# A change to a kernel

A Trainium2 kernel in raw Bass. Each change is traced through the code before it is run; then its result is given, and at the end why.

## The inputs

From the reference program:

~~~python
kernel_name = 'mk_audio_tower_d1_tok_audfeat768_r4_b19ad9'
~~~

The reference program's inputs, by name, type and shape:

~~~text
x: float32 [32, 125, 192]
L0_tok_w: float32 [192, 1]
L0_tok_b: float32 [1]
L0_attn_w_qkv: float32 [576, 192]
L0_attn_b_qkv: float32 [576]
L0_attn_w_proj: float32 [192, 192]
L0_attn_b_proj: float32 [192]
L0_attn_sw_qkv: float32 [576]
L0_attn_sw_proj: float32 [192]
L0_attn_s_a1: float32 [1]
L0_attn_s_attn: float32 [1]
L0_attn_s_a2: float32 [1]
L0_attn_s_a3: float32 [1]
L0_ffn_scale: float32 [192]
L0_ffn_gate_w: float32 [16, 192]
L0_ffn_gate_b: float32 [16]
L0_ffn_w1: float32 [16, 192, 384]
L0_ffn_b1: float32 [16, 384]
L0_ffn_w2: float32 [16, 192, 192]
L0_ffn_b2: float32 [16, 192]
~~~

## The kernel

This version passes the check below. Parts that the changes do not touch are left out, as marked.

~~~python
from contextlib import ExitStack
import numpy as np
import concourse.bass as bass
from concourse import mybir
ALU = mybir.AluOpType
ACT = mybir.ActivationFunctionType
AX = mybir.AxisListType.X
F32 = mybir.dt.float32
F16 = mybir.dt.float16
BF16 = mybir.dt.bfloat16
I8 = mybir.dt.int8
I16 = mybir.dt.int16
I32 = mybir.dt.int32
U16 = mybir.dt.uint16
B, N, C = 32, 125, 192
KEEP = 88
H, DH = 12, 16
E, FF = 16, 192
T = B * KEEP
TT = T // 128
NQ = B // 4
NT = 3 * NQ
MAIN = 96
TAIL = 32
HC = 3
CA, CB = 128, C - 128
XS = 16.0
WS = 64.0
# ... lines 29 to 34 left out
def audio_tower(nc, x, tok_w, tok_b, w_qkv, b_qkv, w_proj, b_proj, sw_qkv, sw_proj, s_a1, s_attn,
                s_a2, s_a3, ffn_scale, gate_w, gate_b, w1, b1, w2, b2, out):
    ctx = ExitStack()
    with ctx:
        def sb(name, shape, dt):
            return ctx.enter_context(nc.sbuf_tensor(name, shape, dt))
# ... lines 41 to 62 left out
        qk8 = carve([6, 384], I8, 1)
        qT = [carve([HC, 384], BF16, 2) for _ in range(2)]
        kT = [carve([HC, 384], BF16, 2) for _ in range(2)]
# ... lines 66 to 68 left out
        vq = [sb(f"vq{i}", [MAIN, 4, H, 32], BF16) for i in range(2)]
        xsel = sb("xsel", [128, NT, C], F32)
        w1s = sb("w1s", [128, 4, E, 2 * FF], F16)
# ... lines 72 to 77 stand in the diff
        S_w = sb("S_w", [128, H, KEEP], U16)
        S_g = sb("S_g", [128, H, KEEP], I16)
        S_rho = sb("S_rho", [128, H, KEEP], I16)
        S_pow = sb("S_pow", [128, H, KEEP], I16)
        S_sq = sb("S_sq", [128, H, KEEP], F32)
        S_e = sb("S_e", [128, H, KEEP], F32)
        S_ratio = sb("S_ratio", [128, H, KEEP], U16)
        S_rb = sb("S_rb", [128, H, KEEP], BF16)
        S_p = sb("S_p", [128, H, KEEP], I16)
# ... lines 87 to 94 left out
        WA = sb("WA", [128, 768 + C], F16)
        WD = sb("WD", [128, 768 + C], F16)
        WpT = sb("WpT", [128, HC, C], BF16)
        wtok = sb("wtok", [N, C], F32)
        idf = sb("idf", [128, 128], F32)
        idh = sb("idh", [128, 128], F16)
        idb = sb("idb", [128, 128], BF16)
        ones = sb("ones", [128, 128], F32)
        lower = sb("lower", [N, N], F32)
        iota = sb("iota", [N, MAIN], F32)
        score = sb("score", [N, B], F32)
        scoreb = sb("scoreb", [N, B], F32)
        rank = sb("rank", [N, B], F32)
        sc = sb("sc", [128, 8], F32)
        inv = sb("inv", [128, 4], F32)
# ... lines 110 to 115 stand in the diff
        isw_n = sb("isw_n", [MAIN, 8], F32)
        vA = sb("vA", [128, C], F32)
# ... lines 118 to 121 left out
        st6 = sb("st6", [128, 3, 6], F32)
        mv = sb("mv", [128, NT, 2], F32)
# ... lines 124 to 138 stand in the diff
        gsig = [carve([2, FF], F32, 4) for _ in range(2)]
        act_f = carve([2, FF], F32, 4)
        aw = [carve([2, 2 * FF], F16, 2) for _ in range(2)]
        aT = [carve([2, 384], F16, 2) for _ in range(2)]
# ... lines 143 to 150 left out
        flat = stage[:, :, :].rearrange("p a b -> p (a b)")
        offs = [0]
        def cut(width):
            offs[0] += TT * width
            return flat[:, offs[0] - TT * width:offs[0]].rearrange("p (t w) -> p t w", t=TT)
        gates, marked = cut(E + 8), cut(E + 8)
        best, keep4 = cut(8), cut(8)
# ... lines 158 to 164 stand in the diff
        pP = pb("pP", [128, 2, 1024], BF16)
        pO = pb("pO", [128, 512], F32)
        pX = pb("pX", [128, 512], F32)
        proj_ps = pP[:, 1, 512:896].bitcast(F32)
        s_all = pS[:, :, 0:HC * KEEP]
        u_all = S_u[:, :, :].rearrange("p (j c) m -> p j (c m)", j=4)
        xsel_ps = [pS[:, 2 * i:2 * i + 2, :].rearrange("p b (t c) -> p (b t) c", t=2)[:, 0:3, 0:C] for i in range(2)]
        bc_ps = [pO[:, 0:4 * N].rearrange("p (b n) -> p b n", b=4), pX[:, 0:4 * N].rearrange("p (b n) -> p b n", b=4)]
# ... lines 173 to 180 left out
        aT_ps = [b[:, 0:384].bitcast(F16).rearrange("p (e n) -> p e n", e=2) for b in (pX, pO)]
        sum_ps = [pP[:, i, :].bitcast(F32)[:, 0:C] for i in range(2)]
        names = """tok_loaded small_loaded pads_zeroed nat_loaded nat8 nat_wide zeroed wt_ps wt_done consts
            iota_ready masks_ready
            scored score_ready diag_ready bcast tied ranked picked gathered evac_x stat_a stat_b var1 root1 rstd1
            norm1 high1 low1 pool_steps xT_tail xr_filled xr_drained qk_cast v_8 v_cast
            scores_ready u_ready max_ready w_ready g_ready rho_ready pow_ready sq_ready e_ready
# ... lines 188 to 194 stand in the diff
            res_ready""".split()
        s = {n: sem(n) for n in names}
        x_loaded = [sem(f"x_loaded{i}") for i in range(4)]
        stage_loaded = [sem(f"stage_loaded{i}") for i in range(2)]
# ... lines 199 to 204 left out
        def low_halves(eng, pairs, full, done):
            eng.tensor_tensor(pairs[:, :, C:256], full[:, :, CA:C], pairs[:, :, CA:C], ALU.subtract).then_inc(done, 1)
            eng.tensor_tensor(pairs[:, :, 256:384], full[:, :, 0:CA], pairs[:, :, 0:CA], ALU.subtract).then_inc(done, 1)
# ... lines 208 to 225 left out
        def _(sp):
            def small(dst, src):
                sp.dma_start(dst, src, allow_slow_non_contiguous=True).then_inc(s["small_loaded"], 16)
            sp.dma_start(wtok[:, :], tok_w.rearrange("c o -> o c").partition_broadcast(N) if False else
                         tok_w.rearrange("c o -> (o c)").partition_broadcast(N)).then_inc(s["tok_loaded"], 16)
# ... lines 231 to 235 left out
            sp.dma_start(w_nat, w_qkv.rearrange("(j p) c -> p j c", p=MAIN)).then_inc(s["nat_loaded"], 16)
            sp.dma_start(wp_nat, w_proj.rearrange("(j p) c -> p j c", p=MAIN)).then_inc(s["nat_loaded"], 16)
# ... lines 238 to 244 left out
            sp.wait_ge(s["pads_zeroed"], 2)
            for j in range(4):
                for dst, src in ((qkA, sw_qkv), (qkB, b_qkv)):
                    small(dst[32 * j:32 * j + DH, :],
                          src[0:2 * C].rearrange("(c j d) -> j d c", j=4, d=DH)[j])
            sp.wait_ge(s["extra_zero"], 1)
            gT = gate_w.rearrange("e c -> c e")
            for dst, src in ((extra[:, 0:E], gT[0:CA]), (extra[0:CB, E:2 * E], gT[CA:C]),
                             (extra[64:64 + CB, E:2 * E], gT[CA:C]),
                             (extra[64:65, 2 * E:3 * E], gate_b.partition_broadcast(1)),
                             (extra[96:97, 2 * E:3 * E], gate_b.partition_broadcast(1)),
# ... lines 256 to 280 stand in the diff
                row = 4 * KEEP * q
                sp.dma_start(base_dram[row:row + 3 * KEEP].rearrange("(i p) c -> p i c", p=KEEP),
                             based[r][0:KEEP, :, :]).then_inc(base_saved[r], 16)
                row += 3 * KEEP
                sp.dma_start(base_dram[row:row + 64].rearrange("(i p) c -> p i c", p=TAIL),
                             based[r][MAIN:128, 0:2, :]).then_inc(base_saved[r], 16)
                sp.dma_start(base_dram[row + 64:row + KEEP],
                             based[r][MAIN:MAIN + KEEP - 64, 2, :]).then_inc(base_saved[r], 16)
            sp.wait_ge(s["tT_drained"], 2 * NT)
            sp.dma_start(tE[0:CB, :], tT[0:CB, 2, :]).then_inc(s["te_copied"], 16)
            for r in range(2):
                sp.wait_ge(base_saved[r], 48 * NQ // 2)
            def load_base(r, t):
                sp.dma_start(base_in[r], base_dram[bass.ts(t, 128), :]).then_inc(base_loaded[r], 16)
            def store(r, t, count):
                sp.wait_ge(s["res_ready"], count)
                sp.dma_start(out_rows[bass.ts(t, 128), :], res[r]).then_inc(out_stored[r], 16)
            for r in range(2):
                sp.sem_inc(out_stored[r], 16)
# ... lines 300 to 306 left out
            for r in range(2):
                sp.wait_ge(out_stored[r], 16 * TT // 2 + 16)
        @block.gpsimd
        def _(pool):
            pool.memset(qkA[:, :], 0.0).then_inc(s["pads_zeroed"], 1)
            pool.memset(qkB[:, :], 0.0).then_inc(s["pads_zeroed"], 1)
            pool.memset(extra[:, :], 0.0).then_inc(s["extra_zero"], 1)
            for t in (idf, idh, idb):
                pool.memset(t[:, :], 0.0).then_inc(s["iota_ready"], 1)
            pool.memset(ones[:, :], 1.0).then_inc(s["iota_ready"], 1)
            pool.memset(lower[:, :], 1.0).then_inc(s["iota_ready"], 1)
            pool.wait_ge(s["iota_ready"], 5)
            for t in (idf, idh, idb):
                pool.affine_select(out=t[:, :], in_=t[:, :], compare_op=ALU.not_equal, fill=1.0, base=0,
                                   pattern=[[-1, 128]], channel_multiplier=1).then_inc(s["masks_ready"], 1)
            pool.affine_select(out=lower[:, :], in_=lower[:, :], compare_op=ALU.is_gt, fill=0.0, base=0,
# ... lines 323 to 329 stand in the diff
            pool.tensor_copy(w_wide[:, :, 0:C], w_i8).then_inc(s["nat_wide"], 1)
            pool.tensor_copy(w_wide[:, :, C:256], w_i8[:, :, CA:C]).then_inc(s["nat_wide"], 1)
# ... lines 332 to 366 stand in the diff
                low_halves(pool, xw, xn, s["low1"])
# ... lines 368 to 384 stand in the diff
            cast_v(0, 0, 1)
            low_x(1)
            def slot(st, n, q):
                i, rn = st % 3, (st // 3 + 1) % 2
                if 2 <= st <= NT + 1:
                    pool.wait_ge(s["o8_ready"], n - 1)
                    if st >= 3:
# ... lines 392 to 397 stand in the diff
                    if i == 2:
                        cast_v(q + 1, rn, 0)
                        cast_v(q + 1, rn, 1)
                if i == 2 and st // 3 + 2 < NQ:
                    low_x(q + 2)
            tile_slots(pool, slot)
            for q in range(NQ):
# ... lines 405 to 415 stand in the diff
                               ALU.subtract).then_inc(s["fw_low"], 1)
        @block.scalar
        def _(act):
            act.wait_ge(s["zeroed"], 7)
            act.wait_ge(s["wt_ps"], 3)
            for dst, src in ((WA, wT_ps[0]), (WD, wT_ps[1])):
                act.activation(dst[:, 0:768].rearrange("p (g d) -> p g d", d=32)[:, :, 0:DH],
# ... lines 423 to 454 stand in the diff
                act.wait_ge(s["scores_ready"], n + 1)
                act.activation(u_all, s_all, ACT.Identity, scale=k(K_UQ)).then_inc(s["u_ready"], 1)
            act.wait_ge(s["consts"], 1)
            high_x(0)
            for c in range(6):
                quant_qk(0, c)
            high_x(1)
            quant_scores(0)
            def slot(st, n, q):
                i, nxt = st % 3, st // 3 + 1 < NQ
                if st < NT:
                    act.wait_ge(s["w_ready"], n + 1)
                    act.wait_ge(s["pow_ready"], n)
                    act.activation(S_g[:, :, :], S_w[:, :, :], ACT.Identity, scale=k(K_IX),
                                   bias=k(K_GB)).then_inc(s["g_ready"], 1)
# ... lines 470 to 473 left out
                if nxt and i == 1:
                    quant_qk(q + 1, 1)
                if 2 <= st <= NT + 1:
                    act.wait_ge(s["o_ready"], n - 1)
# ... lines 478 to 490 stand in the diff
                        act.wait_ge(s["o_ready"], n - 1)
                    act.activation(pTs[0:KEEP, 0:8, :].rearrange("p h n -> p (h n)"), pP[0:KEEP, 0, :],
                                   ACT.Copy).then_inc(s["pTs_ready"], 1)
                    act.wait_ge(s["pT_ready"], 2 * n)
                    act.activation(pTs[0:KEEP, 8:12, :].rearrange("p h n -> p (h n)"), pP[0:KEEP, 1, 0:512],
                                   ACT.Copy).then_inc(s["pTs_ready"], 1)
                if nxt and i == 1:
                    quant_qk(q + 1, 3)
# ... lines 499 to 504 stand in the diff
                if nxt and i == 1:
                    quant_qk(q + 1, 5)
                if st < NT:
                    act.wait_ge(s["ln_ready"], n + 1)
                    act.activation(S_sq[:, :, :], S_sq[:, :, :], ACT.Exp, scale=-1.0).then_inc(s["y_ready"], 1)
            tile_slots(act, slot)
            act.wait_ge(s["var2"], 1)
            act.activation(rs[:, 1, :], rs[:, 0, :], ACT.Sqrt).then_inc(s["root2"], 1)
            act.wait_ge(s["ssq2"], 1)
            act.activation(rs[:, 4, :], rs[:, 3, :], ACT.Sqrt).then_inc(s["root2"], 1)
            for q in range(NQ):
# ... lines 516 to 518 left out
                act.activation(tw[:, :, 0:C], ts_[:, :, :], ACT.Copy).then_inc(s["high2"], 1)
# ... lines 520 to 523 left out
            for col in (0, 64):
                act.activation(fwide[:, :, col:col + E], fw2[:, :, :], ACT.Copy).then_inc(s["fw_high"], 1)
            for g in range(3):
                act.wait_ge(s["fwT_filled"], g + 1)
                m = min(8, TT - 8 * g)
                act.activation(fwT[:, 1024 * g:1024 * g + 128 * m], fwT_psum[g][:, 0:128 * m],
                               ACT.Copy).then_inc(s["fwT_ready"], 1)
# ... lines 531 to 549 left out
        def _(dve):
            chain = [0]
            def link(ins):
                chain[0] += 1
                ins.then_inc(s["dve_chain"], 1)
                dve.wait_ge(s["dve_chain"], chain[0])
# ... lines 556 to 565 left out
            dve.tensor_scalar(scoreb[:, :], score[:, :], sc[0:N, 0:1], None, ALU.add).then_inc(s["score_ready"], 1)
# ... lines 567 to 569 left out
            for j in range(6):
                dve.tensor_scalar(w_i8[:, j, :], w_nat[:, j, :], isw_n[:, j:j + 1], None, ALU.mult).then_inc(s["nat8"], 1)
            for j in range(2):
                dve.tensor_scalar(wp_i8[:, j, :], wp_nat[:, j, :], isw_n[:, 6 + j:7 + j], None, ALU.mult).then_inc(s["nat8"], 1)
# ... lines 574 to 590 left out
            link(dve.tensor_tensor(k(K_KK), kf[:, 15:16], kf[:, 17:18], ALU.subtract))
            link(dve.scalar_tensor_tensor(kf[:, 18:19], sc[:, 1:2], DH ** -0.5, sc[:, 1:2], ALU.mult, ALU.mult))
            link(dve.tensor_tensor(k(K_UQ), kf[:, 18:19], ia, ALU.mult))
            link(dve.tensor_scalar(kf[:, 19:20], sc[:, 1:2], 2.0 ** 111, None, ALU.mult))
            link(dve.tensor_tensor(k(K_CO), kf[:, 19:20], inv[:, 2:3], ALU.mult))
            link(dve.memset(k(K_TINY), TINY))
# ... lines 597 to 602 stand in the diff
            link(dve.tensor_scalar(vB[:, :], vB[:, :], inv[:, 0:1], None, ALU.mult))
            link(dve.tensor_scalar(pA[:, :], pA[:, :], sc[:, 3:4], inv[:, 3:4], ALU.mult, ALU.mult))
            link(dve.tensor_scalar(pB[:, :], pB[:, :], inv[:, 3:4], None, ALU.mult))
            dve.wait_ge(s["extra_loaded"], 16 * 8)
            dve.tensor_scalar(extra[:, :], extra[:, :], WS, None, ALU.mult).then_inc(s["extra_scaled"], 1)
            dve.engine_nop().then_inc(s["consts"], 1) if False else dve.memset(kf[:, 20:21], 0.0).then_inc(s["consts"], 1)
            def stats_x(q):
                dve.wait_ge(s["evac_x"], q + 1)
                for i in range(3):
# ... lines 612 to 614 left out
                    dve.bn_stats(st6[:, i, :], xsel[:, n, :]).then_inc(s["stat_a"], 1)
# ... lines 616 to 620 left out
            for g in range(NQ):
                dve.wait_ge(s["bcast"], g + 1)
# ... lines 623 to 634 left out
                if g >= 2:
                    dve.wait_ge(s["gathered"], g - 1)
# ... lines 637 to 643 left out
            stats_x(NQ - 1)
            dve.wait_ge(s["stat_b"], NT)
            dve.tensor_scalar(rs[:, 0, :], mv[:, :, 1], LN_EPS, None, ALU.add).then_inc(s["var1"], 1)
# ... lines 647 to 662 stand in the diff
                        dve.wait_ge(s["low1"], 2 * q)
                    dve.tensor_scalar(xn[:, i, :], xsel[:, 3 * q + i, :], mv[:, 3 * q + i, 0:1],
                                      rs[:, 3, bass.ds(3 * q + i, 1)], ALU.subtract, ALU.mult).then_inc(s["norm1"], 1)
            def evac_xT(q, i):
                dve.wait_ge(s["xr_filled"], 11 * q + (i + 1))
                dve.tensor_copy(xT[:, :, 3 * MAIN + TAIL * i:3 * MAIN + TAIL * (i + 1)], xT_ps[:, :, MAIN:128]).then_inc(s["xT_tail"], 1)
                dve.tensor_copy(xT[:, :, MAIN * i:MAIN * i + MAIN], xT_ps[:, :, 0:MAIN]).then_inc(s["xr_drained"], 1)
            def scale_v(q, h):
                dve.wait_ge(s["xr_filled"], 11 * q + (10 + h))
                dve.wait_ge(s["v_8"], 2 * q + h)
                dve.tensor_tensor(vacc[0:MAIN], v_ps, vA[0:MAIN, :].unsqueeze(1).broadcast_to([MAIN, 2, C]),
                                  ALU.mult).then_inc(s["xr_drained"], 1)
            def quant_v(q, h, first):
                dve.wait_ge(s["xr_drained"], 11 * q + (10 + h))
                if not first:
                    dve.wait_ge(s["v_cast"], 4 * q + (2 * h - 2))
                dve.tensor_tensor(v8[0:MAIN, 2 * h:2 * h + 2, :], vacc[0:MAIN],
                                  vB[0:MAIN, :].unsqueeze(1).broadcast_to([MAIN, 2, C]), ALU.add).then_inc(s["v_8"], 1)
            dve.wait_ge(s["gathered"], NQ)
# ... lines 682 to 688 left out
            def slot(st, n, q):
                i, nxt = st % 3, st // 3 + 1 < NQ
# ... lines 691 to 708 left out
                if 1 <= st <= NT:
# ... lines 710 to 718 left out
                    dve.tensor_scalar(S_rb[:, :, :], S_ratio[:, :, :], RATIO_M, None, ALU.mult).then_inc(s["rb_ready"], 1)
# ... lines 720 to 726 left out
                if st >= 3:
                    dve.wait_ge(s["pr_a"], n - 2)
                    dve.tensor_tensor(pr8[:, :], pr[:, :], pB[:, :], ALU.add).then_inc(s["pr_b"], 1)
                if st < NT:
                    dve.wait_ge(s["g_ready"], n + 1)
                    dve.wait_ge(s["sq_ready"], n)
                    dve.scalar_tensor_tensor(S_rho[:, :, :], S_g[:, :, :], k(K_X), S_w[:, :, :], ALU.mult,
                                             ALU.subtract).then_inc(s["rho_ready"], 1)
                    dve.wait_ge(s["e_ready"], n)
# ... lines 736 to 741 stand in the diff
                if st >= 3:
                    dve.wait_ge(s["pr_b"], n - 2)
                    dve.scalar_tensor_tensor(xsel[:, m, :], pr8[:, :], sc[:, 4:5], xsel[:, m, :], ALU.mult,
                                             ALU.add).then_inc(s["resid"], 1)
                if nxt and i == 2:
# ... lines 747 to 749 left out
                if st >= 3:
                    dve.wait_ge(s["resid"], n - 2)
                    dve.bn_stats(stb[:, m, :], xsel[:, m, :]).then_inc(s["stats2"], 1)
                if st < NT:
# ... lines 754 to 761 left out
                    dve.tensor_reduce(esum[:, :], S_e[:, :, :], AX, ALU.add).then_inc(s["sum_ready"], 1)
# ... lines 763 to 771 left out
            dve.tensor_scalar(rs[:, 0, :], var, LN_EPS, None, ALU.add).then_inc(s["var2"], 1)
            dve.wait_ge(s["root2"], 1)
            link(dve.reciprocal(rs[:, 2, :], rs[:, 1, :]))
            link(dve.tensor_tensor(rs[:, 3, :], var, rs[:, 2, :], ALU.mult))
            link(dve.tensor_tensor(rs[:, 3, :], rs[:, 3, :], rs[:, 2, :], ALU.mult))
            dve.tensor_scalar(rs[:, 3, :], rs[:, 3, :], LN_EPS, None, ALU.add).then_inc(s["ssq2"], 1)
            dve.wait_ge(s["root2"], 2)
            link(dve.reciprocal(rs[:, 5, :], rs[:, 4, :]))
# ... lines 780 to 785 stand in the diff
                    dve.wait_ge(s["tT_filled"], n + 1)
                    at = 4 * KEEP * q + KEEP * i
                    dve.tensor_copy(tT[:, :, at:at + KEEP], tT_ps[n % 2][:, :, 0:KEEP]).then_inc(s["tT_drained"], 1)
                    at = 4 * KEEP * q + 3 * KEEP + TAIL * i
                    m = min(TAIL, KEEP - TAIL * i)
                    dve.tensor_copy(tT[:, :, at:at + m], tT_ps[n % 2][:, :, MAIN:MAIN + m]).then_inc(s["tT_drained"], 1)
            for q in range(NQ):
# ... lines 793 to 795 left out
                for i in range(3):
                    n = 3 * q + i
                    dve.tensor_scalar(based[r][:, i, :], xsel[:, n, :], rs[:, 1, n:n + 1], rs[:, 0, n:n + 1], ALU.mult,
                                      ALU.add).then_inc(s["base_ready"], 1)
# ... lines 800 to 806 left out
                if q:
                    dve.wait_ge(s["low2"], 2 * q)
# ... lines 809 to 814 left out
            dve.wait_ge(s["scaled2"], NQ)
# ... lines 816 to 887 left out
        def _(pe):
# ... lines 889 to 900 left out
            def gather(g):
                pe.wait_ge(s["picked"], 4 * g + 4)
                if g >= 2:
                    pe.wait_ge(s["evac_x"], g - 1)
                for i in range(3):
                    pe.matmul(xsel_ps[g % 2][0:MAIN, i, :], pick[g % 2][:, i, :], x_in[:, 4 * g + i, :],
                              start=True, stop=True)
                    ins = pe.matmul(xsel_ps[g % 2][MAIN:128, i, :], pick[g % 2][:, 3, TAIL * i:TAIL * i + TAIL],
                                    x_in[:, 4 * g + 3, :], start=True, stop=True)
                ins.then_inc(s["gathered"], 1)
            pe.wait_ge(s["wt_done"], 5)
            for g in range(NQ):
# ... lines 913 to 920 stand in the diff
            gather(NQ - 1)
            pe.wait_ge(s["evac_x"], NQ)
            pe.wait_ge(s["ranked"], B)
            def transpose_x(q, i):
                pe.wait_ge(s["xr_drained"], 11 * q + i)
                src = xw[:, i, :]
                pe.transpose(xT_ps[:, 0, :], src[:, 0:CA], idh[:, :])
                pe.transpose(xT_ps[:, 1, :], src[:, 256:384], idh[:, :])
                pe.transpose(xT_ps[:, 2, :], src[:, CA:CA + 128], idh[:, :]).then_inc(s["xr_filled"], 1)
            def project_qk(q, c):
                pe.wait_ge(s["xr_drained"], 11 * q + (3 + c))
# ... lines 932 to 936 left out
            def project_v(q, h):
                pe.wait_ge(s["xr_drained"], 11 * q + (9 + h))
                for b in range(2):
                    i = 2 * h + b
                    for kind, W in enumerate((WA, WA, WD)):
# ... lines 942 to 948 stand in the diff
                                           (slice(MAIN, 128), 3 * MAIN + TAIL * i, TAIL, 3)):
                        for j in range(4):
                            blk = slice(32 * j, 32 * j + 32)
                            ins = pe.matmul(pS[rows, j, KEEP * c:KEEP * c + KEEP], qT[r][blk, c, at:at + m],
                                            kT[r][blk, c, MAIN * b:MAIN * b + KEEP], start=True, stop=True)
                ins.then_inc(s["scores_ready"], 1)
            pe.wait_ge(s["low1"], 2)
# ... lines 956 to 962 left out
            def slot(st, n, q):
                i, nxt = st % 3, st // 3 + 1 < NQ
# ... lines 965 to 968 left out
                if st < NT - 1:
                    Q = q if (st + 1) % 3 else q + 1
                    scores(n + 1, Q, (st + 1) % 3, ((st + 1) // 3) % 2)
                if nxt and i == 0:
                    pe.wait_ge(s["low1"], 2 * (q + 1) + 2)
# ... lines 974 to 1026 left out
            for q in range(NQ):
                pe.wait_ge(s["low2"], 2 * q + 2)
                for i in range(3):
# ... lines 1030 to 1032 left out
                    src, dst = tw[:, i, :], tT_ps[n % 2]
# ... lines 1034 to 1053 left out
            def pair(st, p, it):
# ... lines 1055 to 1067 left out
                if 2 <= st <= 8 * TT + 1:
# ... lines 1069 to 1072 left out
                    for e in range(2):
                        src = aw[r][:, e, :]
                        dst = aT_ps[r][:, e, :].rearrange("p (k n) -> p k n", k=3)
# ... lines 1076 to 1079 left out
                if st >= 3:
# ... lines 1081 to 1087 left out
                    for e in range(2):
                        ee = 2 * (pst % 8) + e
                        src = aT[1 - r][:, e, :].rearrange("p (k n) -> p k n", k=3)
# ... lines 1091 to 1119 left out
~~~

## The check

Each version is built for the chip and then run in the instruction-level simulator with its race detector on. The run must end, and the outputs must be finite and agree with the reference within bounds. A version can fail by a data race, a semaphore race, a deadlock, NaN or inf, wrong values, a read of memory that it has not written, or a refusal by the build. The simulator fills memory that was never written with NaN and refuses most reads of bytes that still belong to an earlier tile.

## Change 1, to the kernel above

~~~diff
--- before.py
+++ after.py
@@ -72,6 +72,7 @@
         w2s = sb("w2s", [128, 4, E, C], F16)
         tT = sb("tT", [128, 3, T], F16)
         tE = sb("tE", [128, T], F16)
+        fwT = sb("fwT", [MAIN, T], F16)
         gws = sb("gws", [128, 4, E], F16)
         stage = sb("stage", [128, 2, 1536], F32)
         S_u = sb("S_u", [128, H, KEEP], I8)
@@ -110,6 +111,7 @@
         kf = sb("kf", [128, 24], F32)
         ki = sb("ki", [128, 4], I32)
         one_row = sb("one_row", [128, 1], F32)
+        one_ws = sb("one_ws", [128, 1], F32)
         qkA = sb("qkA", [128, 6], F32)
         qkB = sb("qkB", [128, 6], F32)
         sw_n = sb("sw_n", [MAIN, 8], F32)
@@ -124,15 +126,18 @@
         mv2 = sb("mv2", [128, NT, 2], F32)
         rs = sb("rs", [128, 6, NT], F32)
         b2s = sb("b2s", [MAIN, C], F16)
-        w_nat = stage[0:MAIN, 0, 0:6 * C].rearrange("p (j c) -> p j c", j=6)
-        wp_nat = stage[0:MAIN, 1, 0:2 * C].rearrange("p (j c) -> p j c", j=2)
+        stage_in = [stage, tT[:, :, :].rearrange("p a b -> p (a b)").bitcast(F32)[:, 0:3072].rearrange("p (e x) -> p e x", e=2)]
+        w_nat = tE[0:MAIN, :].bitcast(F32)[:, 0:6 * C].rearrange("p (j c) -> p j c", j=6)
+        wp_nat = fwT[:, :].bitcast(F32)[:, 0:2 * C].rearrange("p (j c) -> p j c", j=2)
         w_i8 = S_sq[0:MAIN, :, :].rearrange("p a b -> p (a b)")[:, 0:6 * C // 4].bitcast(I8).rearrange("p (j c) -> p j c", j=6)
         wp_i8 = S_sq[0:MAIN, :, :].rearrange("p a b -> p (a b)")[:, 300:300 + 2 * C // 4].bitcast(I8).rearrange("p (j c) -> p j c", j=2)
         w_wide = S_e[0:MAIN, :, :].rearrange("p a b -> p (a b)")[:, 0:6 * 128].bitcast(F16).rearrange("p (j c) -> p j c", j=6)
         wp_wide = pTs[0:MAIN, :, :].rearrange("p a b -> p (a b)")[:, 0:768].rearrange("p (j h d) -> p j h d", j=2, h=H)
         junk = [buf[0:N, :, :].rearrange("p a b -> p (a b)")[:, C * i:C * i + C] for buf in (S_sq, S_e) for i in range(5)]
-        diag = [w1s[0:N, 0, 8 * i:8 * i + 6, :].rearrange("p a b -> p (a b)").bitcast(F32)[:, 0:4 * N].rearrange("p (b n) -> p b n", b=4) for i in range(2)]
-        pick = [w1s[0:N, 1, 8 * i:8 * i + 6, :].rearrange("p a b -> p (a b)").bitcast(F32)[:, 0:4 * MAIN].rearrange("p (b n) -> p b n", b=4) for i in range(2)]
+        diag = [buf[0:N, :, :].rearrange("p a b -> p (a b)").bitcast(F32)[:, 0:4 * N].rearrange("p (b n) -> p b n", b=4)
+                for buf in (S_g, S_rho, S_rb, S_ratio)]
+        pick = [buf[0:N, :, :].rearrange("p a b -> p (a b)").bitcast(F32)[:, 0:4 * MAIN].rearrange("p (b n) -> p b n", b=4)
+                for buf in (S_pow, S_p)]
         used[0] = 0
         glu = carve([2, FF], F32, 4)
         lin = [carve([2, FF], F32, 4) for _ in range(2)]
@@ -158,7 +163,6 @@
         fw, fw2, fwq = cut(E), cut(E), cut(E)
         fsum, frec = (cut(1).rearrange("p t w -> p (t w)") for _ in range(2))
         fwide = S_sq[:, :, :].rearrange("p a b -> p (a b)")[:, 0:TT * 48].bitcast(F16).rearrange("p (t r) -> p t r", t=TT)
-        fwT = sb("fwT", [MAIN, T], F16)
         extra = sb("extra", [128, 3 * E + C], F32)
         stb = sb("stb", [128, NT, 6], F32)
         pS = pb("pS", [128, 4, 512], F32)
@@ -188,7 +192,7 @@
             sum_ready sum1_ready ln_ready y_ready ratio_ready rb_ready p_ready pT_ready pTs_ready o_ready
             o8_ready oq_ready proj_ready pr_a pr_b resid stats2
             dve_chain root2 var2 ssq2 base_ready base_saved norm2 scaled2 high2 low2 tT_filled tT_drained te_copied
-            te_ones stage_scaled stage_high stage_low extra_loaded extra_scaled extra_high extra_low extra_zero
+            te_ones stage_scaled bias_scaled stage_high stage_low extra_loaded extra_scaled extra_high extra_low extra_zero
             gate_filled gates_ready best_ready keep_ready marked_ready gsub gexp fw_ready fw_zero fw_high fw_low
             fwT_filled fwT_ready
             h_ready g_done l_done gs_ready a_ready hi_ready lo_ready aT_filled aTs_ready mm2_done
@@ -256,25 +260,22 @@
                              (extra[0:E, 3 * E:], b2), (extra[32:32 + E, 3 * E:], b2),
                              (extra[64:64 + E, 3 * E:], b2)):
                 sp.dma_start(dst, src, allow_slow_non_contiguous=True).then_inc(s["extra_loaded"], 16)
-            def load_expert(r, e):
-                def one(dst, src):
-                    sp.dma_start(dst, src).then_inc(stage_loaded[r], 16)
-                one(stage[:, r, 0:384], w1[e, 0:CA, :] if isinstance(e, int) else w1[bass.ds(e, 1), 0:CA, :].rearrange("e k f -> k (e f)"))
+            def load_pair(r, e):
+                st, two = stage_in[r], bass.ds(e, 2)
+                loads = [(st[:, :, 0:384], w1[two, 0:CA, :]), (st[:, :, 768:960], w2[two, 0:CA, :])]
                 for p in (0, 64):
-                    one(stage[p:p + CB, r, 384:768], w1[bass.ds(e, 1), CA:C, :].rearrange("e k f -> k (e f)"))
-                one(stage[:, r, 768:960], w2[bass.ds(e, 1), 0:CA, :].rearrange("e k f -> k (e f)"))
-                for p in (0, 64):
-                    one(stage[p:p + CB, r, 960:1152], w2[bass.ds(e, 1), CA:C, :].rearrange("e k f -> k (e f)"))
+                    loads += [(st[p:p + CB, :, 384:768], w1[two, CA:C, :]), (st[p:p + CB, :, 960:1152], w2[two, CA:C, :])]
+                for dst, src in loads:
+                    sp.dma_start(dst, src.rearrange("e k f -> k e f")).then_inc(stage_loaded[r], 16)
                 for p in (64, 96):
-                    one(stage[p:p + 1, r, 1152:1536], b1[bass.ds(e, 1), :])
-            sp.wait_ge(s["nat8"], 8)
+                    sp.dma_start(st[p:p + 1, :, 1152:1536], b1[two, :].unsqueeze(0)).then_inc(stage_loaded[r], 16)
             sp.wait_ge(s["zeroed"], 7)
-            for e in range(2):
-                load_expert(e, e)
-            with sp.Fori(1, E // 2) as i:
+            for r in range(2):
+                load_pair(r, 2 * r)
+            with sp.Fori(1, E // 4) as i:
                 for r in range(2):
-                    sp.wait_ge(s["stage_low"], i * 10 + 5 * (r - 1))
-                    load_expert(r, i * 2 + r)
+                    sp.wait_ge(s["stage_low"], i * 20 + 10 * (r - 1))
+                    load_pair(r, i * 4 + 2 * r)
             for q in range(NQ):
                 r = q % 2
                 sp.wait_ge(s["base_ready"], 3 * (q + 1))
@@ -323,7 +324,7 @@
                                pattern=[[-1, N]], channel_multiplier=1).then_inc(s["masks_ready"], 1)
             pool.iota(iota[:, :], [[1, MAIN]], base=0, channel_multiplier=0,
                       allow_small_or_imprecise_dtypes=True).then_inc(s["masks_ready"], 1)
-            for t in (WA, WD, stage[:, 0, 1152:1536], stage[:, 1, 1152:1536], vq[0], vq[1], wp_wide):
+            for t in (WA, WD, stage[:, :, 1152:1536], stage_in[1][:, :, 1152:1536], vq[0], vq[1], wp_wide):
                 pool.memset(t[tuple([slice(None)] * len(t.shape))], 0.0).then_inc(s["zeroed"], 1)
             pool.wait_ge(s["zeroed"], 7)
             pool.wait_ge(s["nat8"], 8)
@@ -332,35 +333,38 @@
             for j in range(2):
                 pool.tensor_copy(wp_wide[:, j, :, 0:DH],
                                  wp_i8[:, j, :].rearrange("p (h d) -> p h d", d=DH)).then_inc(s["nat_wide"], 1)
+            def low_extra():
+                pool.wait_ge(s["extra_high"], 4)
+                for done, (dst, a, b) in enumerate(((gws[:, 1, :], extra[:, 0:E], gws[:, 0, :]),
+                                                    (gws[0:CB, 3, :], extra[0:CB, E:2 * E], gws[0:CB, 2, :]),
+                                                    (gws[96:128, 3, :], extra[96:128, 2 * E:3 * E], gws[96:128, 3, :]),
+                                                    (b2s[64:MAIN, :], extra[64:MAIN, 3 * E:], b2s[64:MAIN, :]))):
+                    pool.wait_ge(s["extra_low"], done)
+                    pool.tensor_tensor(dst, a, b, ALU.subtract).then_inc(s["extra_low"], 1)
+            def low_expert(m, e, r, half):
+                st, done = stage_in[r][:, half, :], m * 10 + 5 * half
+                pool.wait_ge(s["stage_high"], m * 3 + 3)
+                for k_, (rows, kind, ws, at, width) in enumerate(((slice(0, 128), 0, w1s, 0, 384), (slice(0, CB), 2, w1s, 384, 384),
+                                                                  (slice(96, 128), 3, w1s, 1152, 384), (slice(0, 128), 0, w2s, 768, C),
+                                                                  (slice(0, CB), 2, w2s, 960, C))):
+                    if k_ or half:
+                        pool.wait_ge(s["stage_low"], done + k_)
+                    pool.tensor_tensor(ws[rows, min(kind + 1, 3), e, :], st[rows, at:at + width],
+                                       ws[rows, kind, e, :], ALU.subtract).then_inc(s["stage_low"], 1)
             pool.wait_ge(s["score_ready"], 1)
             for g in range(NQ):
-                if g >= 2:
-                    pool.wait_ge(s["bcast"], g - 1)
-                pool.tensor_tensor(diag[g % 2], idf[0:N, 0:N].unsqueeze(1).broadcast_to([N, 4, N]),
+                if g >= 4:
+                    pool.wait_ge(s["bcast"], g - 3)
+                pool.tensor_tensor(diag[g % 4], idf[0:N, 0:N].unsqueeze(1).broadcast_to([N, 4, N]),
                                    scoreb[:, 4 * g:4 * g + 4].unsqueeze(2).broadcast_to([N, 4, N]),
                                    ALU.mult).then_inc(s["diag_ready"], 1)
-            pool.wait_ge(s["extra_high"], 4)
-            for done, (dst, src) in enumerate(((gws[:, 1, :], (extra[:, 0:E], gws[:, 0, :])),
-                                               (gws[0:CB, 3, :], (extra[0:CB, E:2 * E], gws[0:CB, 2, :])),
-                                               (gws[96:128, 3, :], (extra[96:128, 2 * E:3 * E], gws[96:128, 3, :])),
-                                               (b2s[64:MAIN, :], (extra[64:MAIN, 3 * E:], b2s[64:MAIN, :])))):
-                pool.wait_ge(s["extra_low"], done)
-                pool.tensor_tensor(dst, src[0], src[1], ALU.subtract).then_inc(s["extra_low"], 1)
-            pool.wait_ge(s["extra_low"], 4)
-            pool.wait_ge(s["gathered"], NQ)
-            def low_expert(r, e, n, done):
-                pool.wait_ge(s["stage_high"], n + 3)
-                for m, (dst, a, b) in enumerate((
-                        (w1s[:, 1, e, :], stage[:, r, 0:384], w1s[:, 0, e, :]),
-                        (w1s[0:CB, 3, e, :], stage[0:CB, r, 384:768], w1s[0:CB, 2, e, :]),
-                        (w1s[96:128, 3, e, :], stage[96:128, r, 1152:1536], w1s[96:128, 3, e, :]),
-                        (w2s[:, 1, e, :], stage[:, r, 768:960], w2s[:, 0, e, :]),
-                        (w2s[0:CB, 3, e, :], stage[0:CB, r, 960:1152], w2s[0:CB, 2, e, :]))):
-                    pool.wait_ge(s["stage_low"], done + m)
-                    pool.tensor_tensor(dst, a, b, ALU.subtract).then_inc(s["stage_low"], 1)
-            with pool.Fori(0, E // 2) as i:
-                for r in range(2):
-                    low_expert(r, i * 2 + r, i * 6 + 3 * r, i * 10 + 5 * r)
+                if g == 3:
+                    low_extra()
+                    pool.wait_ge(s["extra_low"], 4)
+                if g >= 4:
+                    low_expert((g - 4) // 2, g - 4, (g - 4) // 2 % 2, g % 2)
+            for e in range(4, 8):
+                low_expert(e // 2, e, e // 2 % 2, e % 2)
             def low_x(q):
                 pool.wait_ge(s["norm1"], 3 * q + 3)
                 pool.wait_ge(s["high1"], q + 1)
@@ -368,17 +372,16 @@
             def settled():
                 pool.sem_inc(s["pool_steps"], 1)
             def cast_qk(q, r):
-                for dst, c in ((qT, 0), (kT, HC)):
-                    pool.wait_ge(s["xr_drained"], 11 * q + (6 + c))
+                for c in range(2 * HC):
+                    pool.wait_ge(s["xr_drained"], 11 * q + (4 + c))
                     settled()
-                    pool.tensor_copy(dst[r][:, :, :], qk8[:, c:c + HC, :]).then_inc(s["qk_cast"], 1)
+                    pool.tensor_copy((qT, kT)[c // HC][r][:, c % HC, :], qk8[:, c, :]).then_inc(s["qk_cast"], 1)
             def cast_v(q, r, h):
                 pool.wait_ge(s["v_8"], 2 * q + (h + 1))
                 settled()
                 for b in range(2):
                     pool.tensor_copy(vq[r][:, 2 * h + b, :, 0:DH],
                                      v8[0:MAIN, 2 * h + b, :].rearrange("p (h d) -> p h d", d=DH)).then_inc(s["v_cast"], 1)
-            pool.wait_ge(s["stage_low"], 5 * E)
             low_x(0)
             cast_qk(0, 0)
             cast_v(0, 0, 0)
@@ -392,6 +395,17 @@
                         pool.wait_ge(s["proj_ready"], n - 2)
                     settled()
                     pool.tensor_copy(oq[:, :], o8[:, :]).then_inc(s["oq_ready"], 1)
+                if st == 0:
+                    pool.wait_ge(s["nat8"], 8)
+                    pool.wait_ge(s["low1"], 4)
+                    pool.memset(tE[64:128, :], 0.0).then_inc(s["te_ones"], 1)
+                    for m, p in enumerate((64, 96)):
+                        pool.wait_ge(s["te_ones"], m + 1)
+                        pool.memset(tE[p:p + 1, :], XS).then_inc(s["te_ones"], 1)
+                    pool.wait_ge(s["te_ones"], 3)
+                if i == 0 and 3 <= st <= 12:
+                    for half in range(2):
+                        low_expert(q + 3, q * 2 + (6 + half), (st // 3 + 3) % 2, half)
                 if st // 3 + 1 < NQ:
                     if i == 1:
                         cast_qk(q + 1, rn)
@@ -405,11 +419,6 @@
                 pool.wait_ge(s["scaled2"], q + 1)
                 pool.wait_ge(s["high2"], q + 1)
                 low_halves(pool, tw, ts_, s["low2"])
-            pool.wait_ge(s["low2"], 2 * NQ)
-            pool.memset(tE[64:128, :], 0.0).then_inc(s["te_ones"], 1)
-            for n, p in enumerate((64, 96)):
-                pool.wait_ge(s["te_ones"], n + 1)
-                pool.memset(tE[p:p + 1, :], XS).then_inc(s["te_ones"], 1)
             pool.wait_ge(s["te_ones"], 3)
             pool.wait_ge(s["fw_high"], 2)
             pool.tensor_tensor(fwide[:, :, 32:32 + E], fw2[:, :, :], fwide[:, :, 0:E],
@@ -423,32 +432,46 @@
                                src[:, 0:2 * C].rearrange("p (g d) -> p g d", d=DH), ACT.Copy).then_inc(s["wt_done"], 1)
                 act.activation(dst[:, 768:768 + C], src[:, 2 * C:3 * C], ACT.Copy).then_inc(s["wt_done"], 1)
             act.activation(WpT[:, :, :], wpT_ps, ACT.Copy).then_inc(s["wt_done"], 1)
-            for q in range(NQ):
-                act.wait_ge(s["gathered"], q + 1)
-                act.activation(xsel[:, 3 * q:3 * q + 3, :], xsel_ps[q % 2], ACT.Copy).then_inc(s["evac_x"], 1)
-            act.wait_ge(s["var1"], 1)
-            act.activation(rs[:, 1, :], rs[:, 0, :], ACT.Sqrt).then_inc(s["root1"], 1)
             act.wait_ge(s["extra_scaled"], 1)
             for dst, src in ((gws[:, 0, :], extra[:, 0:E]), (gws[:, 2, :], extra[:, E:2 * E]),
                              (gws[64:128, 3, :], extra[64:128, 2 * E:3 * E]), (b2s[:, :], extra[0:MAIN, 3 * E:])):
                 act.activation(dst, src, ACT.Copy).then_inc(s["extra_high"], 1)
-            def high_expert(r, e, n):
-                act.wait_ge(s["stage_scaled"], n + 3)
-                act.activation(w1s[:, 0:4:2, e, :], stage[:, r, 0:768].rearrange("p (k f) -> p k f", k=2),
+            def high_bias(m, e, r):
+                act.wait_ge(s["bias_scaled"], m + 1)
+                act.activation(w1s[64:128, 3, bass.ds(e, 2), :], stage_in[r][64:128, :, 1152:1536],
                                ACT.Copy).then_inc(s["stage_high"], 1)
-                act.activation(w2s[:, 0:4:2, e, :], stage[:, r, 768:1152].rearrange("p (k f) -> p k f", k=2),
+                act.wait_ge(s["stage_scaled"], m + 1)
+                act.activation(w2s[:, 0:4:2, bass.ds(e, 2), :].rearrange("p k e f -> p e k f"),
+                               stage_in[r][:, :, 768:1152].rearrange("p e (k f) -> p e k f", k=2),
                                ACT.Copy).then_inc(s["stage_high"], 1)
-                act.activation(w1s[64:128, 3, e, :], stage[64:128, r, 1152:1536], ACT.Copy).then_inc(s["stage_high"], 1)
-            with act.Fori(0, E // 2) as i:
-                for r in range(2):
-                    high_expert(r, i * 2 + r, i * 6 + 3 * r)
+            def high_w1(e, r):
+                act.activation(w1s[:, 0:4:2, bass.ds(e, 2), :].rearrange("p k e f -> p e k f"),
+                               stage_in[r][:, :, 0:768].rearrange("p e (k f) -> p e k f", k=2),
+                               ACT.Copy).then_inc(s["stage_high"], 1)
+            act.wait_ge(s["consts"], 1)
+            for q in range(NQ):
+                act.wait_ge(s["gathered"], q + 1)
+                act.activation(xsel[:, 3 * q:3 * q + 3, :], xsel_ps[q % 2], ACT.Copy).then_inc(s["evac_x"], 1)
+                if q % 2 == 0:
+                    m, r = q // 2, q // 2 % 2
+                    st = stage_in[r]
+                    act.wait_ge(stage_loaded[r], 128 * (m // 2 + 1))
+                    act.activation(st[64:128, :, 1152:1344], st[64:128, :, 1152:1344], ACT.Copy, scale=WS)
+                    act.activation(st[64:128, :, 1344:1536], st[64:128, :, 1344:1536], ACT.Identity, scale=WS,
+                                   bias=one_ws[64:128, :]).then_inc(s["bias_scaled"], 1)
+                    act.activation(st[:, :, 0:1152], st[:, :, 0:1152], ACT.Copy, scale=WS).then_inc(s["stage_scaled"], 1)
+                    high_bias(m, q, r)
+                else:
+                    high_w1(q - 1, q // 2 % 2)
+            act.wait_ge(s["var1"], 1)
+            act.activation(rs[:, 1, :], rs[:, 0, :], ACT.Sqrt).then_inc(s["root1"], 1)
             def high_x(q):
                 act.wait_ge(s["norm1"], 3 * q + 3)
                 act.activation(xw[:, :, 0:C], xn[:, :, :], ACT.Copy).then_inc(s["high1"], 1)
             def quant_qk(q, c):
                 act.wait_ge(s["xr_filled"], 11 * q + (4 + c))
                 if c == 0:
-                    act.wait_ge(s["qk_cast"], 2 * q)
+                    act.wait_ge(s["qk_cast"], 6 * q)
                 act.activation(qk8[:, c, :], pX[:, 0:384], ACT.Identity, scale=qkA[:, c:c + 1],
                                bias=qkB[:, c:c + 1]).then_inc(s["xr_drained"], 1)
             def quant_scores(n):
@@ -478,13 +501,17 @@
                     if st >= 3:
                         act.wait_ge(s["oq_ready"], n - 2)
                     act.activation(o8[:, :], pO[:, 0:384], ACT.Identity, scale=k(K_CO)).then_inc(s["o8_ready"], 1)
-                if nxt and i == 1:
-                    quant_qk(q + 1, 2)
+                late = i == 0 and 3 <= st <= 12
+                if late:
+                    r = (st // 3 + 3) % 2
+                    high_bias(q + 3, q * 2 + 6, r)
                 if st < NT:
                     act.wait_ge(s["rho_ready"], n + 1)
                     if st >= 1:
                         act.wait_ge(s["ratio_ready"], n)
                     act.activation(S_sq[:, :, :], S_rho[:, :, :], ACT.Square, bias=k(K_NB2)).then_inc(s["sq_ready"], 1)
+                if nxt and i == 1:
+                    quant_qk(q + 1, 2)
                 if 1 <= st <= NT:
                     act.wait_ge(s["pT_ready"], 2 * n - 1)
                     if st >= 2:
@@ -499,6 +526,8 @@
                     quant_qk(q + 1, 4)
                 if i == 2 and st // 3 + 2 < NQ:
                     high_x(q + 2)
+                if late:
+                    high_w1(q * 2 + 6, r)
                 if st < NT:
                     act.wait_ge(s["e_ready"], n + 1)
                     act.activation(S_sq[:, :, :], S_e[:, :, :], ACT.Ln, bias=k(K_TINY)).then_inc(s["ln_ready"], 1)
@@ -597,6 +626,7 @@
             link(dve.memset(one_row[:, :], 0.0))
             for p in (64, 96):
                 link(dve.memset(one_row[p:p + 1, :], 1.0))
+            link(dve.tensor_scalar(one_ws[:, :], one_row[:, :], WS, None, ALU.mult))
             link(dve.tensor_scalar(qkA[:, :], qkA[:, :], inv[:, 0:1], 1.0 / XS, ALU.mult, ALU.mult))
             link(dve.tensor_scalar(qkB[:, :], qkB[:, :], inv[:, 0:1], None, ALU.mult))
             link(dve.tensor_scalar(vA[:, :], vA[:, :], inv[:, 0:1], 1.0 / XS, ALU.mult, ALU.mult))
@@ -647,16 +677,6 @@
             dve.wait_ge(s["root1"], 1)
             link(dve.reciprocal(rs[:, 2, :], rs[:, 1, :]))
             link(dve.tensor_scalar(rs[:, 3, :], rs[:, 2, :], XS, None, ALU.mult))
-            def scale_expert(r, i):
-                dve.wait_ge(stage_loaded[r], i * 128 + 128)
-                dve.tensor_scalar(stage[:, r, 0:1152], stage[:, r, 0:1152], WS, None, ALU.mult).then_inc(s["stage_scaled"], 1)
-                dve.tensor_scalar(stage[64:128, r, 1152:1344], stage[64:128, r, 1152:1344], WS, None,
-                                  ALU.mult).then_inc(s["stage_scaled"], 1)
-                dve.tensor_scalar(stage[64:128, r, 1344:1536], stage[64:128, r, 1344:1536], one_row[64:128, :], WS, ALU.add,
-                                  ALU.mult).then_inc(s["stage_scaled"], 1)
-            with dve.Fori(0, E // 2) as i:
-                for r in range(2):
-                    scale_expert(r, i)
             def norm_x(q):
                 for i in range(3):
                     if i == 0:
@@ -736,6 +756,14 @@
                     dve.tensor_scalar(S_pow[:, :, :], S_g[:, :, :], 127.0, 128.0, ALU.add, ALU.mult).then_inc(s["pow_ready"], 1)
                 if nxt and i == 0:
                     evac_xT(q + 1, 2)
+                if i == 0 and 3 <= st <= 12:
+                    r = (st // 3 + 3) % 2
+                    stg = stage_in[r]
+                    dve.wait_ge(stage_loaded[r], q * 64 + 64 * (5 - r))
+                    dve.tensor_scalar(stg[64:128, :, 1152:1344], stg[64:128, :, 1152:1344], WS, None, ALU.mult)
+                    dve.tensor_scalar(stg[64:128, :, 1344:1536], stg[64:128, :, 1344:1536], one_row[64:128, :], WS,
+                                      ALU.add, ALU.mult).then_inc(s["bias_scaled"], 1)
+                    dve.tensor_scalar(stg[:, :, 0:1152], stg[:, :, 0:1152], WS, None, ALU.mult).then_inc(s["stage_scaled"], 1)
                 if nxt and i == 2:
                     quant_v(q + 1, 0, False)
                     scale_v(q + 1, 1)
@@ -780,6 +808,7 @@
             link(dve.scalar_tensor_tensor(rs[:, 5, :], rs[:, 5, :], XS, rs[:, 2, :], ALU.mult, ALU.mult))
             link(dve.scalar_tensor_tensor(rs[:, 0, :], mean, -1.0, rs[:, 2, :], ALU.mult, ALU.mult))
             link(dve.tensor_scalar(rs[:, 1, :], rs[:, 2, :], 1.0, None, ALU.add))
+            dve.wait_ge(s["stage_low"], 5 * E)
             def evac_tT(q):
                 for i in range(3):
                     n = 3 * q + i
@@ -913,8 +942,8 @@
                 pe.wait_ge(s["diag_ready"], g + 1)
                 if g >= 2:
                     pe.wait_ge(s["ranked"], 4 * (g - 1))
-                pe.matmul(bc_ps[g % 2].rearrange("p b n -> p (b n)") if False else (pO, pX)[g % 2][:, 0:4 * N],
-                          ones[0:N, :], diag[g % 2].rearrange("p b n -> p (b n)"),
+                pe.matmul((pO, pX)[g % 2][:, 0:4 * N],
+                          ones[0:N, :], diag[g % 4].rearrange("p b n -> p (b n)"),
                           start=True, stop=True).then_inc(s["bcast"], 1)
                 if g >= 1:
                     gather(g - 1)
@@ -942,7 +971,7 @@
                         ins = pe.matmul(v_ps[:, b, :], xT[:, kind, MAIN * i:MAIN * i + MAIN], W[:, 768:768 + C], start=kind == 0, stop=kind == 2)
                 ins.then_inc(s["xr_filled"], 1)
             def scores(n, Q, i, r):
-                pe.wait_ge(s["qk_cast"], 2 * Q + 2)
+                pe.wait_ge(s["qk_cast"], 6 * Q + 6)
                 pe.wait_ge(s["u_ready"], n)
                 for c in range(HC):
                     for rows, at, m, b in ((slice(0, MAIN), MAIN * i, MAIN, i),
~~~

### Trace

1. The diff, in order.
   - `fwT` is declared earlier and `one_ws` is new.
   - `stage_in[1]` is a float32 view of `tT`; `w_nat` moves to `tE` and `wp_nat` to `fwT`.
   - `diag` gets four buffers (`S_g`, `S_rho`, `S_rb`, `S_ratio`), and `pick` moves to `S_pow` and `S_p`.
   - `bias_scaled` is a new semaphore.
   - SP: `load_pair` loads two experts per slot, and the `nat8` wait goes.
   - Pool: zeroing list, `low_extra`, a new `low_expert`, `diag` depth 4, `cast_qk` per column, `tE` ones at slot 0, late low halves.
   - ACT: scaling and high halves are interleaved with `evac_x`; late halves sit in slots; `quant_qk(q+1, 2)` moves; `qk_cast` waits scale by 6.
   - DVE: `one_ws`, `scale_expert` removed, late scaling in slots, a `stage_low` wait before `evac_tT`.
   - PE: `diag[g % 4]` and `qk_cast` 6Q+6.

2. Sizes of the views.
   - `tT` has 3*2816 = 8448 f16 = 4224 f32, and 3072 are used.
   - `tE` holds 1408 f32 and `w_nat` needs 1152. `fwT` holds 1408 and `wp_nat` needs 384.
   - Each S buffer has 1056 two-byte elements = 528 f32, against 500 for `diag` and 384 for `pick`.
   - New space is one 4-byte column, so no sum is needed.

3. Does a load miss bytes that are read later? `load_pair` fills columns 0:384 and 768:960 on all rows. Columns 384:768 and 960:1152 are filled on rows 0:64 and 64:128. The bias goes to rows 64 and 96. Bias rows 65:96 and 97:128 come from the two memsets of `[:, :, 1152:1536]`, and SP waits `zeroed` 7. The list still has seven entries. Eight DMAs per pair give 128. Shapes agree: `[128,2,384]` from "k e f", and `[1,2,384]` from `unsqueeze(0)`.

4. Slot reuse by SP. Pair p = 2i+r waits `i*20 + 10*(r-1)`: p=2 waits 10, p=3 waits 20, p=4 waits 30, p=7 waits 60. Each value equals the end of pair p-2 at ten per pair, so the overwrite follows the last low read.

5. Is `stage_low` sound although `if k_ or half` drops the first wait of each pair? The next pair's first operation neither reads nor overwrites what the previous one wrote. Could its increment stand in for an unfinished one? The increments come from one engine's queue, the pattern that `diag_ready` has over its first buffers. The Trainium skill's PSUM page calls the GpSimdE queue strict FIFO. Its GPSIMD page warns that cores may run ahead, yet an instruction's completion joins all eight cores. Each core takes instructions in order, so the later completion cannot come first.

6. Early ACT trips. q=0: m=0, wait `stage_loaded[0]` 128. q=2: m=1, slot 1, 128. q=4: m=2, 256. q=6: m=3, 256. `high_bias` adds two to `stage_high` and `high_w1(q-1)` adds the third, so 3m+3 is reached at odd q=2m+1. The scaling of the first bias half has no increment, but `bias_scaled` rides on the next ACT instruction, and ACT is strict FIFO. `high_bias` waits `bias_scaled` m+1 and `stage_scaled` m+1 before reading, which also covers `high_w1`. The value (b*WS + WS) on rows 64 and 96 equals the former (b+1)*WS; elsewhere `one_ws` is 0. `one_ws` is written before `consts`, which ACT waits for.

7. Can the startup engines wait in a ring? Pool at g=4 issues diag 4, then needs `stage_high` 3. That needs ACT q=1, `gathered` 2, and PE trip g=2 with `diag_ready` 3, already given. At g=6 it needs `stage_high` 6, so `gathered` 4, so diag 5, given. ACT q=4 needs `stage_low` 10, which Pool reaches at g=5. ACT q=6 needs 20, reached at g=7 after `stage_high` 6 from q=3. Experts 4..7 come after diag 8 and need q=5 and q=7. No ring.

8. `diag` reuse: g=4 waits `bcast` 1, g=7 waits 4, which is the reader of buffer g%4 each time. The first main-loop write of `S_g` follows `w_ready`, behind scores that PE issues after all broadcasts and gathers. DVE waits `gathered` 8 before its slots, covering `S_pow`. The experts' high halves now write `w1s` and `w2s` before the last gather; `diag` and `pick` have left `w1s`. The definition of `x_in` is left out, so no overlap can be shown.

9. Late pairs. Slots 3, 6, 9, 12 give q=1..4, m=q+3=4..7 and experts 2q+6 = 8, 10, 12, 14. r = (st//3+3)%2 = 0,1,0,1. The DVE wait q*64+64*(5-r) gives 384, 384, 512, 512, the third and fourth loads of each slot. `stage_low` ends at 80, and DVE waits for 80 before writing `tT`. That wait also precedes the gate views of `stage`. `tile_slots` is left out; a middle loop of six slots over 3..14 would agree with `3 <= st <= 12`.

10. `bias_scaled` and `stage_scaled` now have ACT, then DVE, as producers. Can DVE's fifth come before ACT's fourth? DVE passes `root1` before any slot, and ACT issues `root1` after its whole q loop and its own waits for 4. Ordered.

11. Late ring? ACT `high_bias` waits for DVE scaling, which stands behind rho, pow and `evac_xT(q+1, 2)`. rho needs `g_ready`, issued earlier in the ACT slot, and `sq_ready` n from the slot before; pow needs `e_ready` n. `evac_xT` needs a PE transpose; if PE placed it behind this slot's `pTs_ready`, a ring would close. Those PE lines are left out, so this is residual risk. Pool waits for `high_w1` only after its `oq` copy, so projection is not held.

12. `cast_qk`: column c waits `xr_drained` 11q+4+c, exactly the increment of `quant_qk(q, c)` after three x drains. Six increments per q match `quant_qk`'s 6q and scores' 6Q+6. Moving `quant_qk` 2 behind the square keeps its order before 3; the square needs rho, whose `pr_a` n-2 belongs to earlier tiles.

13. `tE`: DMA into `w_nat`, DVE reads, `nat8` 8, then Pool's memset of rows 64:128, each later write behind `te_ones`. Rows 0:64 come from SP after `tT_drained`. `fwT` is filled only late by ACT. SP's dropped `nat8` wait protected `stage`, which no longer holds the weights.

14. Operands: the rearranged ACT outputs have three free dimensions, `[2,2,384]` for `w1s` and `[2,2,192]` for `w2s`; partition starts 64 and 96 match between inputs and scalars; Pool touches SBUF only.

15. Weighing: no printed line leads to a fault. The riskiest new access is slot reuse in `tT`, closed by the `stage_low` waits of steps 4 and 9. The remaining doubt is the unseen PE order of step 11 and the home of `x_in`. The forecast is a pass.

Verdict before the run: it passes the check (chance of passing: 77 in 100).

### Result

The version passed the check.

## Why change 1 passed

A near version failed with a data race:

~~~text
RaceCondition: Serialization hazard (Pool instruction with Q7 core 4 writing SBUF partitions 64-79 then Pool instruction with Q7 core 0 writing SBUF partitions 64-79): the earlier instruction is Pool instruction #95 and engine Pool is only synchronized with Pool instructions through #83 when the current instruction issues; two Q7 cores both reading, or both writing, the same 16 SBUF partitions at the same time can corrupt data and hang the Pool engine (seen on trn2 hardware). Make the Pool engine wait for the earlier instruction's completion before it issues the current one.
Earlier instruction:
[cut]
~~~

From that version to this one:

~~~diff
--- before.py
+++ after.py
@@ -398,4 +398,5 @@
                 if st == 0:
                     pool.wait_ge(s["nat8"], 8)
+                    pool.wait_ge(s["low1"], 4)
                     pool.memset(tE[64:128, :], 0.0).then_inc(s["te_ones"], 1)
                     for m, p in enumerate((64, 96)):
~~~

The easiest place to break is the block under `if st == 0:`, new at that point of Pool's stream. `pool.memset(tE[64:128, :], 0.0)` starts at partition 64, so Q7 core 0 writes partitions 64-79. The instructions just before it, the two `tensor_tensor` of `low_x(1)`, write all 128 rows of `xw` from partition 0, so core 4 writes 64-79. The buffers differ, but the two cores meet on the same 16 partitions.

`pool.wait_ge(s["low1"], 4)` closes this. `low_x(0)` and `low_x(1)` give two increments each, so 4 means the last of them has completed. The wait on `nat8` concerns DVE's reads of `w_nat` and orders nothing on Pool.

The near version lacks only that line. Its message names core 4 then core 0 on partitions 64-79, earlier instruction #95, synchronization only through #83. Six `cast_qk` copies, four `cast_v` copies and two low halves make twelve, 84 to 95, so #95 is likely the second low half of `low_x(1)`. The rule comes from the message. The following one-row memsets are held by `te_ones`, and the operations starting at 96 in `low_expert` by `stage_low`. The simulator's pass settles nothing about the chip.

The trace in hindsight. The forecast was right, but no step reached the wait that decides it. Step 13 follows `tE` through `nat8` and `te_ones` and leaves out `low1`. Step 5 names the warning that cores may run ahead, yet applies it only to `stage_low` counts, not to operands with different start partitions. Step 15 is false in "The riskiest new access is slot reuse in `tT`": the near run shows it is the `tE` memset, held by `low1` 4. The recounted waits of steps 4, 6, 7, 9 and 12 agree with the code. Steps 8, 9 and 11 rested partly on left-out lines (`x_in`, `tile_slots`, PE order); the pass settles, for the simulator, the doubts about a ring and an overlap.

To carry over. When a Pool instruction whose operand starts at partition 64 or 96 is moved behind Pool work that starts at 0, check that Pool waits for that work's completion, even if the buffers differ.
